# A change to a kernel

A Trainium2 kernel in raw Bass. Each change is traced through the code before it is run; then its result is given, and at the end why.

## The inputs

From the reference program:

~~~python
kernel_name = 'mk_gnn_preln_d4_gnn_r32_7f8534'
~~~

The reference program's inputs, by name, type and shape:

~~~text
x: float32 [3125, 256]
src: int32 [50000]
dst: int32 [50000]
edge_weight: float32 [50000]
L0_gnn_eps: float32 [1]
L0_gnn_W1: float32 [256, 256]
L0_gnn_b1: float32 [256]
L0_gnn_g1: float32 [256]
L0_gnn_be1: float32 [256]
L0_gnn_W2: float32 [256, 256]
L0_gnn_b2: float32 [256]
L0_gnn_g2: float32 [256]
L0_gnn_be2: float32 [256]
L1_gnn_W1: float32 [256, 256]
L1_gnn_b1: float32 [256]
L1_gnn_W2: float32 [512, 256]
L1_gnn_b2: float32 [256]
L1_gnn_Wl: float32 [512, 256]
L1_gnn_bl: float32 [256]
L1_gnn_root_idx: int32 [128]
L2_gnn_W: float32 [256, 256]
L2_gnn_b: float32 [256]
L3_gnn_W1: float32 [256, 1024]
L3_gnn_att_src1: float32 [4, 256]
L3_gnn_att_dst1: float32 [4, 256]
L3_gnn_b1: float32 [1024]
L3_gnn_gn_w: float32 [1024]
L3_gnn_gn_b: float32 [1024]
L3_gnn_gn_ms: float32 [1024]
L3_gnn_W2: float32 [1024, 256]
L3_gnn_att_src2: float32 [1, 256]
L3_gnn_att_dst2: float32 [1, 256]
L3_gnn_b2: float32 [256]
~~~

## The kernel

This version passes the check below. Parts that the changes do not touch are left out, as marked.

~~~python
from contextlib import ExitStack
import concourse.bass as bass
from concourse import mybir
ALU = mybir.AluOpType
ACT = mybir.ActivationFunctionType
F32 = mybir.dt.float32
BF16 = mybir.dt.bfloat16
# ... lines 8 to 13 stand in the diff
NB = N // Q
D = 256
KT = D // 128
E = 50000
EP = 128
# ... lines 19 to 27 left out
CT = WIDE // 128
ROWS = NB * 128
# ... lines 30 to 40 left out
HALF = [(0, 13), (13, 12)]
COLS = [nj * Q for j0, nj in HALF]
CHUNKS = [[(0, 4 * Q), (4 * Q, 4 * Q), (8 * Q, 4 * Q), (12 * Q, Q)], [(0, 4 * Q), (4 * Q, 4 * Q), (8 * Q, 4 * Q)]]
MGROUPS = [[(0, 4), (4, 4), (8, 4), (12, 1)], [(0, 4), (4, 4), (8, 4)]]
PAIRS_OF = [[(b, min(2, nj - b)) for b in range(0, nj, 2)] for j0, nj in HALF]
# ... lines 46 to 48 left out
PB = NB // PARTS
PW = PB * Q
LCHUNKS = [(0, 3 * Q), (3 * Q, 2 * Q)]
PUNITS = [(g, part) for g in range(len(SIZES)) for part in range(PARTS)]
def slots_of(units):
    slot, width, count, prior = [], [], [], []
    at, user, uses = 0, {}, [0] * 4
    for i, (g, part) in enumerate(units):
# ... lines 57 to 67 left out
        at = (at + w) % 4
    return slot, width, count, prior, uses
SLOT, WIDTH, COUNT, PRIOR, USES = slots_of(PUNITS)
LAYERS = 6
TS = 3
CS = 3
STEPS = 2 * HEADS
LCR = 6
HCR = 6
# ... lines 77 to 86 stand in the diff
    def value(self):
        return self.n if self.iv is None else self.iv * self.per + self.n
    def mark(self, ins):
        self.n += 1
        ins.then_inc(self.sem, 1)
    def join(self, but=0):
        self.eng.wait_ge(self.sem, self.value() - but)
# ... lines 94 to 104 left out
def gnn_stack(nc, x, src, dst, edge_weight, eps0, W01, b01, g01, be01, W02, b02, g02, be02,
              W11, b11, W12, b12, Wl1, bl1, root_idx, W2, b2, W31, as31, ad31, b31, gnw, gnb, gnms,
              W32, as32, ad32, b32, out):
    with ExitStack() as ctx:
        sems = {}
        def S(name):
            if name not in sems:
                sems[name] = ctx.enter_context(nc.semaphore(name))
            return sems[name]
        def sb(name, shape, dt=F32):
            return ctx.enter_context(nc.sbuf_tensor(name, shape, dt))
        pairs = nc.dram_tensor("pairs", (TRASH + (2 * SC + 1) * 128, 2), F32, kind="Internal").ap()
        wt_d = nc.dram_tensor("wt_d", (NB, 128, N), F32, kind="Internal").ap()
        ct_d = nc.dram_tensor("ct_d", (NB, 128, N), U16, kind="Internal").ap()
        uv_d = [nc.dram_tensor(f"uv{s}_d", (HEADS + 1, 2, COLS[s]), F32, kind="Internal").ap() for s in range(2)]
        WCH = [(h0 * Q + o, w) for h, (h0, nh) in enumerate(HALF) for o, w in CHUNKS[h]]
# ... lines 121 to 135 stand in the diff
        LW = COLS[0]
        HW = LW // 2 + 1
# ... lines 138 to 142 left out
        def stage_at(i):
            s, h = divmod(SLOT[i], 2)
            w = WSTF[s][:, h * 2 * PW:(h + WIDTH[i]) * 2 * PW]
            c = CSTF[s][:, h * PW:(h + WIDTH[i]) * PW].bitcast(U16)
# ... lines 147 to 153 stand in the diff
        pjunk = PT[:, 4 * D:4 * D + 4 * Q]
        LC = [R[:, TR * LW + s * HW:TR * LW + (s + 1) * HW].bitcast(U16) for s in range(LCR)]
# ... lines 156 to 159 left out
        yT = Fb[:, N:N + YR * 4 * Q].rearrange("p (s c) -> p s c", s=YR)
        aggT = [t[:, 0:2 * LW].rearrange("p (k c) -> p k c", k=KT) for t in (Xf, Fb)]
# ... lines 162 to 168 stand in the diff
        gst = wB[:, 0:CT * NYC * 6].rearrange("p (t c s) -> p t c s", t=CT, c=NYC)
# ... lines 170 to 175 left out
        cols = sb("cols", [128, 6, KT])
# ... lines 177 to 179 left out
        ones = sb("ones", [128, 128])
# ... lines 181 to 183 left out
        node = sb("node", [128, NB])
# ... lines 185 to 190 stand in the diff
        bst = sb("bst", [128, KT, 7, 6])
        mv = sb("mv", [128, CT, 2])
        aff = sb("aff", [128, 6, CT])
# ... lines 194 to 196 left out
        iota = ag[:, :, :].rearrange("p a f -> p (a f)")[:, 0:4 * Q]
# ... lines 198 to 250 left out
        ps = ctx.enter_context(nc.psum_tensor("ps", [128, 8, 512], F32))
# ... lines 252 to 255 left out
        NE = HALF[0][1]
        CBE = [(j, min(4, NE - j)) for j in range(0, NE, 4)]
        CBL = [(j, min(4, NB - j)) for j in range(NE, NB, 4)]
        QG = [(k, j, nj) for j, nj in CBL for k in range(KT)]
        EARLY = [(j, half) for j in range(NE) for half in range(2)]
# ... lines 261 to 267 stand in the diff
        EARLY_MAX = {}
        for j in range(14, NB):
            n0 = sum(len(v) for v in EARLY_MAX.values())
# ... lines 271 to 278 left out
        def items(k):
# ... lines 280 to 284 left out
            for c in range(nc_ + 1):
                if c < nc_:
                    seq += [("mid", c, co) for co in range(KT)]
                if c:
                    seq += [("bn", b0, nb) for b0, nb in PAIRS_OF[h] if 4 * (c - 1) <= b0 < 4 * c]
# ... lines 290 to 295 stand in the diff
        PLAN[1][0] = [2]
        for k in range(LAYERS):
            at = 1 if k + 1 < 4 else 2
# ... lines 299 to 302 left out
            if k == 1:
# ... lines 304 to 312 stand in the diff
            if k == 4:
# ... lines 314 to 320 left out
        for a_, (it, k) in enumerate(AUX):
# ... lines 322 to 325 left out
        EVA = [sum(4 if i % 2 == 0 else 3 for i in range(k)) for k in range(LAYERS + 1)]
        EVD = [3 * k for k in range(LAYERS + 1)]
# ... lines 328 to 341 left out
        base, total = {}, 0
        for stage_name, groups in (("hw", len(HW_SEQ)), ("y2", KT * len(NCH)), ("l0", len(JP)),
                                   ("h5", len(QG)), ("z3", NB)):
            base[stage_name] = total
# ... lines 346 to 351 stand in the diff
            half = k % 2
# ... lines 353 to 363 left out
        DQ = [(2, 0, 2 * Q), (2, 1, 0)]
# ... lines 365 to 384 left out
        LNP = [(0, 0, NB), (1, 0, NB)] + [(l,) + HALF[h] for l in (2, 3) for h in range(2)]
        LNAT = 9
        WLOADS = 25
        def lnpart(l, half):
            return l if l < 2 else 2 * l - 2 + half
        NCHH = [(HALF[h][0] * Q + o, w) for h in range(2) for o, w in CHUNKS[h]]
        colb = sb("colb", [128, 2 * KT])
        @block.sync
        def _(sp):
# ... lines 394 to 401 left out
            def features_in():
                for p0, p1 in PART:
# ... lines 404 to 410 stand in the diff
            sp.dma_start(pairs[TRASH:TRASH + (2 * SC + 1) * 128, :].rearrange("(p c) t -> p (c t)", p=128),
                         R[:, 0:2 * (2 * SC + 1)]).then_inc(S("zero_tail"), 16)
# ... lines 413 to 464 left out
            sp.wait_ge(S("deg_done"), len(PUNITS))
# ... lines 466 to 471 stand in the diff
                if q >= TS:
                    sp.wait_ge(S("l12_pe"), q - TS + 1)
                sp.dma_start(TL[q % TS][:, 0:w], wt_d[j, :, c0:c0 + w]).then_inc(S(f"t_in{q % TS}"), 16)
                if q in SCAN_AT:
                    m = SCAN_AT[q]
                    if m >= CS:
                        sp.wait_ge(S("cn_made"), m - CS + 1)
                    count_load(m, m % NB, m // NB)
            for q in range(4 * NB, 6 * NB):
# ... lines 481 to 490 stand in the diff
            def uv_rows(n, row, half, set_):
# ... lines 492 to 504 left out
            def result_out(p, i):
                y0 = first_of(p) + 1 + len(CHUNKS[p % 2])
                if y0 <= i < y0 + 2 * len(CHUNKS[p % 2]):
# ... lines 508 to 514 stand in the diff
                sp.wait_ge(S("l3_max"), len(EARLY) + r - LCR + 1)
# ... lines 516 to 578 left out
        def _(pool):
# ... lines 580 to 651 left out
            for k in range(NMG - 2, NMG):
# ... lines 653 to 658 stand in the diff
                    pool.wait_ge(S("l3_max"), r - ES + 1)
# ... lines 660 to 704 left out
        def _(pe):
# ... lines 706 to 779 left out
# ... lines 780 to 786 stand in the diff
                if what == "turn":
# ... lines 788 to 847 left out
            def aux_item(a):
# ... lines 849 to 851 left out
                if it == "norms":
                    pe.wait_ge(S("vsq_made"), 1)
                    for f in range(KT):
                        last = mm(ps[:, 7, 0:HEADS], ones[:, :], vsq[:, f, :], start=f == 0, stop=f == KT - 1)
# ... lines 856 to 861 stand in the diff
                    if kk in (0, KT):
# ... lines 863 to 877 stand in the diff
# ... lines 878 to 907 left out
            def early_scores(g):
# ... lines 909 to 915 left out
                for j in range(j0, j0 + nj):
                    for f in range(KT):
# ... lines 918 to 923 stand in the diff
                if layer == 0:
                    pe.wait_ge(S("ln_done"), NB + j + 1)
# ... lines 926 to 948 stand in the diff
                if k == 0:
                    if j == 0:
                        pe.wait_ge(S("aux_dve"), 1)
# ... lines 952 to 956 left out
# ... lines 957 to 962 stand in the diff
# ... lines 963 to 1071 left out
            def unit(q, rows):
# ... lines 1073 to 1086 left out
                if k < DPE:
                    if j == 0 and k:
                        pe.wait_ge(S("den_out"), k)
                    nb, first, at = DQ[half]
                    for c in range(4):
                        last = mm(ps[c * 32:(c + 1) * 32, 6, at:at + nb * Q], ones[0:Q, 0:32],
# ... lines 1093 to 1098 stand in the diff
                if q < NB:
# ... lines 1100 to 1153 left out
        def _(act):
# ... lines 1155 to 1162 left out
            for t in WSTF[1:] + CSTF[1:] + [PT[:, :]]:
                a(t[96:128, :], nothing.to_broadcast([32, t.shape[1]]), ACT.Copy).then_inc(S("stage_clear"), 1)
            for r in range(FIRST_ROUNDS):
                act.wait_ge(S(f"first_two{r % LAND}"), 32 * (r // LAND + 1))
# ... lines 1167 to 1179 stand in the diff
# ... lines 1180 to 1202 left out
            for i, (g, part) in enumerate(PUNITS):
# ... lines 1204 to 1207 left out
                for b in range(PB):
# ... lines 1209 to 1211 left out
                    a(cst[0:Q, b, 0:nb * Q], ps[0:Q, 5 + 2 * (n % 2), 0:nb * Q], ACT.Copy).then_inc(S("tr_ev"), 1)
                    if b == 0 and i:
                        plane_store(i - 1)
# ... lines 1215 to 1223 stand in the diff
                          bias=aff[:, 3, c:c + 1]).then_inc(S(bn + "_done"), 1)
# ... lines 1225 to 1236 left out
            act.wait_ge(S("deg_max"), 1)
# ... lines 1238 to 1244 stand in the diff
                    if c < 3:
                        dst, src_ = aggL[:, 0, o:o + w], ps[:, bank_of(0, c)[0], 0:w]
                        if k // 2 == 1:
                            a(dst, src_, ACT.Identity, bias=colb[:, 0:1]).then_inc(S("evA"), 1)
                        else:
                            a(dst, src_, ACT.Copy).then_inc(S("evA"), 1)
                    elif k // 2 == 1:
                        for f in range(KT):
# ... lines 1253 to 1259 stand in the diff
                if k == 3:
                    normalise(2, 0, H)
            for q in range(4 * NB, 6 * NB):
# ... lines 1263 to 1283 stand in the diff
                act.wait_ge(S("l3_a"), q + 1)
# ... lines 1285 to 1341 left out
        def _(dve):
            v_ = nc.vector
            tt, ts, stt, cp = v_.tensor_tensor, v_.tensor_scalar, v_.scalar_tensor_tensor, v_.tensor_copy
            link = Chain(dve, S("dve_chain"))
            v_.memset(dst_i[EFULL:ECC, ELAST:CW], N).then_inc(S("edge_pad"), 1)
            v_.memset(src_i[EFULL:ECC, ELAST:CW], EPAD).then_inc(S("edge_pad"), 1)
# ... lines 1348 to 1354 stand in the diff
                link(ts(tmp, tmp, ROUND, None, ALU.add))
# ... lines 1356 to 1379 left out
            dve.wait_ge(S("edge_pe"), 3)
# ... lines 1381 to 1387 stand in the diff
                if c == 0:
# ... lines 1389 to 1427 left out
            for t in range(NSC):
# ... lines 1429 to 1465 left out
                    stats_of(t - STAT0)
# ... lines 1467 to 1473 stand in the diff
                    for c, (n0, nn) in enumerate(NCHH):
# ... lines 1475 to 1483 left out
            for i, (g, part) in enumerate(PUNITS):
# ... lines 1485 to 1493 left out
                for c, (o, w) in enumerate(LCHUNKS):
# ... lines 1495 to 1508 left out
                    if c == 0:
                        if seen:
                            dve.wait_ge(S("diag"), seen)
# ... lines 1512 to 1522 stand in the diff
                    for c in range(KT):
                        dve.wait_ge(S("ring_ev"), base[y] + n + 1)
                        link.mark(v_.bn_stats(bst[:, c, m, :], buf[:, c, n0:n0 + nn]))
                        n += 1
                link.join()
# ... lines 1528 to 1534 stand in the diff
            link.join()
# ... lines 1536 to 1542 stand in the diff
            bn_affine("bn1", 1, 2, aff[:, 5, 0:KT], ALU.add)
# ... lines 1544 to 1571 left out
            def aux_in(a):
# ... lines 1573 to 1576 left out
                elif it[0] == "turn":
                    nj = CBE[it[1]][1]
                    if it[2] == KT:
                        cp(FE[:, :, 0:nj * Q], ps[:, 7, 0:KT * nj * Q].rearrange("p (k n) -> p k n", k=KT))\
# ... lines 1581 to 1591 stand in the diff
                elif it == "rootr1":
                    cp(rootr[0:Q, :], ps[0:Q, 7, 0:D]).then_inc(S("aux_dve"), 1)
                    dve.wait_ge(S("aux_dve"), a + 1)
# ... lines 1595 to 1616 left out
                    dve.sem_inc(S("bn_ready"), nb)
# ... lines 1618 to 1630 left out
                else:
# ... lines 1632 to 1638 left out
                    dve.sem_inc(S("aux_dve"), 1)
# ... lines 1640 to 1646 stand in the diff
                    dst, src_ = aggL[:, 1, o:o + w], ps[:, bank_of(1, c)[0], 0:w]
                    if k // 2 == 1:
                        ts(dst, src_, colb[:, 1:2], None, ALU.add).then_inc(S("evD"), 1)
# ... lines 1650 to 1657 left out
                for c, (o, w) in enumerate(CHUNKS[k % 2]):
                    t = aggL[:, 0, o:o + w] if c < 3 else aggL[:, :, o:o + w]
                    dve.wait_ge(S("evA"), EVA[k] + c + 1)
                    stt(t, t, 0.01, t, ALU.mult, ALU.max).then_inc(S("f3A"), 1)
# ... lines 1662 to 1674 stand in the diff
                    w = min(acc.shape[1], COLS[half] - o)
                    t, c = C16[m % CS][0:Q, o:o + w], acc[0:Q, 0:w]
                    if j:
# ... lines 1678 to 1685 stand in the diff
                dve.wait_ge(S("att_in"), 32)
# ... lines 1687 to 1733 left out
            for q in range(LAYERS * NB):
# ... lines 1735 to 1738 left out
                if q == 5 * NB + 7:
# ... lines 1740 to 1750 stand in the diff
                        dve.wait_ge(S("aux_pe"), 3)
# ... lines 1752 to 1756 left out
                    if a == LAST[4]:
# ... lines 1758 to 1769 stand in the diff
                if k == 5 and j in EARLY_MAX:
# ... lines 1771 to 2014 left out
def kernel(**inputs):
# ... lines 2016 to 2021 left out
    for name in _INS:
        a = _np.ascontiguousarray(inputs[name])
        arrays["in_" + name] = a
        args.append(nc.dram_tensor("in_" + name, a.shape, _mybir.dt.from_np(a.dtype), kind="ExternalInput").ap())
    args.append(nc.dram_tensor("out_0", (N, D), F32, kind="ExternalOutput").ap())
# ... lines 2027 to 2029 left out
~~~

## The check

Each version is built for the chip and then run in the instruction-level simulator with its race detector on. The run must end, and the outputs must be finite and agree with the reference within bounds. A version can fail by a data race, a semaphore race, a deadlock, NaN or inf, wrong values, a read of memory that it has not written, or a refusal by the build. The simulator fills memory that was never written with NaN and refuses most reads of bytes that still belong to an earlier tile.

## Change 1, to the kernel above

~~~diff
--- before.py
+++ after.py
@@ -8,6 +8,7 @@
 I32 = mybir.dt.int32
 U32 = mybir.dt.uint32
 U16 = mybir.dt.uint16
+F32R = mybir.dt.float32r
 AX_X = mybir.AxisListType.X
 N = 3125
 Q = 125
@@ -77,10 +78,14 @@
 TR = 4
 YR = 6
 LATER = 2
+RANKS = 16
+EXACT = 4096.0
 LN_EPS = 1e-5
 BN_EPS = 1e-5
 ROUND = 12582912.0
 CREDIT = 2
+BN_AT = {"bn1": 1, "bn2": 2}
+ROWS_OUT = (2, 20)
 class Chain:
     def __init__(self, eng, sem):
         self.eng, self.sem, self.n, self.iv, self.per = eng, sem, 0, None, 0
@@ -121,15 +126,20 @@
         wide_d = [nc.dram_tensor(f"wide{c}_d", (128, CT, w), F32, kind="Internal").ap() for c, (o, w) in enumerate(WCH)]
         den_d = [[nc.dram_tensor(f"den{a}{h}_d", (128, COLS[h] - 8 * Q), F32, kind="Internal").ap() for h in range(2)]
                  for a in range(2)]
+        hl_d = [nc.dram_tensor(f"{t}_d", (N, D), F32, kind="Internal").ap() for t in ("high", "low")]
         x_d = nc.dram_tensor("x_d", (Q, NB * D), F32, kind="Internal").ap()
         pair_rows = pairs[0:TRASH, :].rearrange("(i p c) t -> i p c t", p=128, c=ROW)
+        def pair_sb(name, shape):
+            at = -(-nc.sbuf_base // 32) * 32
+            plain = sb(name, shape)
+            return plain, nc.alloc_sbuf_tensor_at(name + "r", shape, F32R, offset=at)
         X = sb("X", [128, NB, D])
-        H = sb("H", [128, NB, D])
-        B = sb("B", [128, NB * D])
+        H, HR = pair_sb("H", [128, NB, D])
+        B, B_r = pair_sb("B", [128, NB * D])
         Fb = sb("Fb", [128, KT * N])
-        R = sb("R", [128, 4 * N])
+        R, R_r = pair_sb("R", [128, 4 * N])
         PT = sb("PT", [128, 4 * 4 * Q])
-        Bn = B[:, :].rearrange("p (j f) -> p j f", f=D)
+        Bn, BR = [t[:, :].rearrange("p (j f) -> p j f", f=D) for t in (B, B_r)]
         F = Fb[:, :].rearrange("p (k n) -> p k n", k=KT)
         G = R[:, 0:2 * N].rearrange("p (k n) -> p k n", k=KT)
         Xf, Hf = [t[:, :, :].rearrange("p j f -> p (j f)") for t in (X, H)]
@@ -147,7 +157,14 @@
             return w.rearrange("p (b c) -> p b c", b=PB), c.rearrange("p (b c) -> p b c", b=PB)
         aggL = R[:, 0:2 * LW].rearrange("p (k c) -> p k c", k=KT)
         C16 = [R[:, 2 * LW + s * HW:2 * LW + (s + 1) * HW].bitcast(U16) for s in range(CS)]
-        TL = [R[:, 2 * N + s * LW:2 * N + (s + 1) * LW] for s in range(TS)]
+        TW_ = LW + 1
+        TL, TLr = [[t[:, 2 * N + s * TW_:2 * N + (s + 1) * TW_] for s in range(TS)] for t in (R, R_r)]
+        UPPER = R[:, 2 * N + TS * TW_:2 * N + TS * TW_ + Q]
+        Bn0 = Fb[:, 0:HALF[0][1] * D].rearrange("p (j f) -> p j f", f=D)
+        F0 = HALF[0][1] * D
+        rest_c = Fb[0:RANKS, F0 + HW:F0 + HW + N // 2 + 1].bitcast(U16)
+        rest_b = Fb[0:RANKS, F0 + HW:F0 + HW + N // 2 + 1].bitcast(BF16)
+        picked = R[0:RANKS, 2 * LW + CS * HW:2 * LW + CS * HW + 2 * D]
         f2T = Fb[:, 0:2 * LW].rearrange("p (k c) -> p k c", k=KT)
         cnp = [[(0, Fb[:, 2 * LW:3 * LW])], [(0, Fb[:, 3 * LW:KT * N]), (11 * Q, PT[:, 1600:1600 + Q])]]
         tmp = [PT[:, s * 2 * D:(s + 1) * 2 * D] for s in range(2)]
@@ -162,7 +179,10 @@
         wA = sb("wA", [128, 5 * KT * D])
         w01, w02, w11 = [wA[:, k * KT * D:(k + 1) * KT * D].rearrange("p (k n) -> p k n", k=KT) for k in range(3)]
         w12 = wA[:, 3 * KT * D:5 * KT * D].rearrange("p (k n) -> p k n", k=2 * KT)
-        wB = sb("wB", [128, 4 * KT * D])
+        wB, wBr = pair_sb("wB", [128, 4 * KT * D])
+        rest_r = wBr[0:RANKS, 2 * KT * D:3 * KT * D]
+        rest_f = rest_r.bitcast(F32)
+        rest_t = PT[0:RANKS, 4 * D:4 * D + 4 * Q]
         wl1 = wB[:, 0:2 * KT * D].rearrange("p (k n) -> p k n", k=2 * KT)
         w2, w2T = [wB[:, k * KT * D:(k + 1) * KT * D].rearrange("p (k n) -> p k n", k=KT) for k in (2, 3)]
         NYC = len(CHUNKS[0]) + len(CHUNKS[1])
@@ -185,6 +205,8 @@
         pick = sb("pick", [128, NB])
         norm = sb("norm", [128, NB])
         cnn = sb("cnn", [128, NB])
+        sel = sb("sel", [128, 12])
+        sel_u = sb("sel_u", [128, 2], U32)
         rootc = sb("rootc", [128, KT])
         rootr = sb("rootr", [128, D])
         ald = sb("ald", [128, NB, HEADS])
@@ -261,7 +283,13 @@
         LATE = [(j, half) for half in range(2) for j in range(NE, NB)]
         ES = 3
         HE = [len(EARLY[i::ES]) if i < ES else 0 for i in range(HCR)]
-        EB = [t.bitcast(U16) for t in (Fb[:, 2 * LW:2 * LW + HW], wB[:, 0:HW], R[:, TR * LW + LCR * HW:TR * LW + (LCR + 1) * HW])]
+        S1 = TR * LW + (LCR + 1) * HW
+        most = R[:, S1:S1 + 2 * NB]
+        ladder = [R[:, S1 + 2 * NB + i * (16 + NB):S1 + 2 * NB + (i + 1) * (16 + NB)] for i in range(2)]
+        S2 = S1 + 2 * NB + 2 * (16 + NB)
+        flag, rank, named, junk = [R[:, S2 + i * NB:S2 + (i + 1) * NB] for i in range(4)]
+        idp = R[:, S2 + 4 * NB:S2 + 4 * NB + RANKS]
+        EB = [t.bitcast(U16) for t in (Fb[:, F0:F0 + HW], wB[:, 0:HW], R[:, TR * LW + LCR * HW:TR * LW + (LCR + 1) * HW])]
         macc0 = [PT[:, 0:LW], wA[:, 0:COLS[1]]]
         FE = wA[:, COLS[1]:COLS[1] + KT * 4 * Q].rearrange("p (k n) -> p k n", k=KT)
         EARLY_S = {13: 0, 15: 1, 17: 2, 18: 3}
@@ -290,6 +318,7 @@
             return seq
         SCAN = 2 * NB
         SCAN_AT = {7 + n * 4 // 3: n for n in range(SCAN)}
+        DONE = [(k + 1) * NB + max(k - 3, 0) for k in range(LAYERS)]
         AUX = [("w2T", None)] + [("root1", None), ("rootr1", None)]
         PLAN = [[[] for j in range(NB)] for k in range(LAYERS + 1)]
         PLAN[0][NB - 1] = [1]
@@ -304,9 +333,9 @@
                 AUX.append(("rootr2", None))
                 PLAN[2][at].append(len(AUX) - 1)
             if k == 2:
-                for h in range(2):
-                    AUX.append((("sums", h), None))
-                    PLAN[3][at + h].append(len(AUX) - 1)
+                for n, it in enumerate(("ranks", "ids")):
+                    AUX.append((it, None))
+                    PLAN[3][9 + n].append(len(AUX) - 1)
             if k == 3:
                 AUX.append(("norms", None))
                 PLAN[4][10].append(len(AUX) - 1)
@@ -346,6 +375,8 @@
             total += groups
         def bank_of(f, c):
             return (f * 3 + c, 0) if c < 3 else (6, f * Q)
+        def cast_of(n):
+            return n + n // NB
         def ev_acts(k):
             return 4 if k % 2 == 0 else 3
         def results(k):
@@ -404,7 +435,7 @@
                     sp.dma_start(X[p0:p1, :, :], x.rearrange("(j p) f -> p j f", p=Q)[p0:p1]).then_inc(S("x_in"), 16)
                 sp.dma_start(idx_i[:, 0:1], root_idx[0:1].partition_broadcast(128)).then_inc(S("idx_in"), 16)
                 sp.dma_start(small[:, 0:1], eps0.partition_broadcast(128)).then_inc(S("idx_in"), 16)
-                sp.dma_start(w01[:, :, :], W01.rearrange("(k p) n -> p k n", p=128)).then_inc(S("w01_in"), 16)
+                sp.dma_start(w01[:, :, :], W01.rearrange("(k p) n -> p k n", p=128)).then_inc(S("idx_in"), 16)
             sp.wait_ge(S("zero_made"), 1)
             flat = pairs[0:TRASH, :].rearrange("(i p r c) t -> i p r (c t)", p=128, r=ZR, c=ROW // ZR)
             zero = R[:, 0:2 * ROW // ZR].unsqueeze(1).to_broadcast([128, ZR, 2 * ROW // ZR])
@@ -466,6 +497,12 @@
             def count_load(m, j, half):
                 c0, w = HALF[half][0] * Q, COLS[half]
                 sp.dma_start(C16[m % CS][:, 0:w], ct_d[j, :, c0:c0 + w]).then_inc(S(f"c16_in{m % CS}"), 16)
+            def rows_out(half):
+                j0, nj = HALF[half]
+                sp.wait_ge(S("bn_ready"), NB + j0 + nj)
+                for t, rows in zip(hl_d, (BR, HR)):
+                    sp.dma_start(t.rearrange("(j p) f -> p j f", p=Q)[:, j0:j0 + nj, :], rows[0:Q, j0:j0 + nj, :].bitcast(F32))\
+                        .then_inc(S("high_low"), 16)
             for q in range(4 * NB):
                 k, j = divmod(q, NB)
                 c0, w = HALF[k % 2][0] * Q, COLS[k % 2]
@@ -481,10 +518,12 @@
                 k, j = divmod(q, NB)
                 n = q - 4 * NB
                 if n >= CS:
-                    sp.wait_ge(S("cast"), n - CS + 1)
+                    sp.wait_ge(S("cast"), cast_of(n - CS) + 1)
                 else:
                     sp.wait_ge(S("cn_made"), SCAN)
                 count_load(SCAN + n, j, k % 2)
+                if n in ROWS_OUT:
+                    rows_out(ROWS_OUT.index(n))
             def lc_load(r, j, half):
                 sp.dma_start(LC[r % LCR][:, 0:COLS[half]], ct_d[j, :, HALF[half][0] * Q:HALF[half][0] * Q + COLS[half]])\
                     .then_inc(S(f"lc_in{r % LCR}"), 16)
@@ -508,7 +547,7 @@
                     y_store(p, (i - y0) // KT, (i - y0) % KT)
                 if p < STEPS - 2 and i == first_of(p) - 1:
                     uv_rows(p + 2, p // 2 + 1, p % 2, 0)
-            sp.wait_ge(S("l12_pe"), 6 * NB)
+            sp.wait_ge(S("l12_pe"), DONE[5])
             for r in range(LCR):
                 lc_load(r, *LATE[r])
             for r in range(LCR, len(LATE)):
@@ -653,6 +692,20 @@
                 first_two(k)
                 last_two(k)
                 pool.sem_inc(S("rounds_done"), 1)
+            pool.wait_ge(S("t_in0"), 16)
+            for s in range(TS):
+                g.memset(TLr[s][:, LW:TW_].bitcast(F32), 0.0).then_inc(S("pool_consts"), 1)
+            link(g.memset(UPPER, 1.0))
+            g.affine_select(out=UPPER, in_=UPPER, compare_op=ALU.is_gt, fill=0.0, base=0, pattern=[[1, Q]],
+                            channel_multiplier=-1).then_inc(S("pool_consts"), 1)
+            pool.wait_ge(S("rest_made"), 2)
+            pool.wait_ge(S("l12_pe"), 4 * NB)
+            by_place, by_node = [bass.IndirectOffsetOnAxis(ap=sel_u[0:RANKS, i:i + 1], axis=0) for i in range(2)]
+            pool.indirect_dma_start(rest_c[:, 0:N], None, ct_d.rearrange("b p n -> (b p) n"), by_place)\
+                .then_inc(S("picked"), 16)
+            pool.wait_ge(S("high_low"), 64)
+            for i in range(2):
+                pool.indirect_dma_start(picked[:, i * D:(i + 1) * D], None, hl_d[i], by_node).then_inc(S("picked_hl"), 16)
             pool.wait_ge(S("aux_pe"), LAST[3] + 1)
             for r, (j, half) in enumerate(EARLY):
                 if r >= ES:
@@ -780,7 +833,7 @@
             pe.wait_ge(S("merged"), NSC)
             pe.wait_ge(S("ln_done"), 1 * NB)
             pe.wait_ge(S("eps_made"), 1)
-            pe.wait_ge(S("w01_in"), 16)
+            pe.wait_ge(S("idx_in"), 48)
             for n, (what, g, x_) in enumerate(HW_SEQ):
                 j, nj = CB[g]
                 ring_wait("hw", n)
@@ -856,6 +909,12 @@
                     for f in range(CT):
                         last = mm(ps[:, 7, HEADS:HEADS + 1], ones[:, :], vsb[:, f:f + 1], start=f == 0, stop=f == CT - 1,
                                   skip_group_check=True)
+                elif it == "ranks":
+                    pe.wait_ge(S("pool_consts"), 8 + TS)
+                    pe.wait_ge(S("rest_made"), 1)
+                    last = mm(ps[0:Q, 7, 0:1], UPPER[0:Q, :], ladder[1][0:Q, 15 + NB:16 + NB], start=True, stop=True)
+                elif it == "ids":
+                    last = mm(ps[0:RANKS, 7, 0:1], idp[0:Q, :], ones[0:Q, 0:1], start=True, stop=True)
                 elif it[0] == "turn":
                     g, kk = it[1], it[2]
                     j0, nj = CBE[g]
@@ -863,15 +922,8 @@
                         pe.wait_ge(S("ln_done"), 3 * NB + j0 + nj)
                     for n, f in enumerate(range(KT) if kk == KT else [kk]):
                         for m in range(nj):
-                            last = tr(ps[:, 7, (n * nj + m) * Q:(n * nj + m + 1) * Q], Bn[0:Q, j0 + m, f * 128:(f + 1) * 128],
+                            last = tr(ps[:, 7, (n * nj + m) * Q:(n * nj + m + 1) * Q], Bn0[0:Q, j0 + m, f * 128:(f + 1) * 128],
                                       ident[0:Q, 0:Q])
-                elif it[0] == "sums":
-                    pe.wait_ge(S("cn_made"), (it[1] + 1) * NB)
-                    for o, acc in cnp[it[1]]:
-                        for b in range(min(acc.shape[1], COLS[it[1]] - o) // Q):
-                            at = o // Q + b
-                            last = mm(ps[0:Q, 7, at:at + 1], acc[0:Q, b * Q:(b + 1) * Q], ones[0:Q, 0:1],
-                                      start=True, stop=True, skip_group_check=True)
                 elif it == "rootr1" or it == "rootr2":
                     pe.wait_ge(S("rootb"), 1 if it == "rootr1" else 2)
                     w = w12 if it == "rootr1" else wl1
@@ -918,6 +970,42 @@
                         last = mm(ps[0:Q, 6, j * 2 * HEADS:(j + 1) * 2 * HEADS], FE[:, f, (j - j0) * Q:(j - j0 + 1) * Q],
                                   va[:, f, :], start=f == 0, stop=f == KT - 1, skip_group_check=True)
                 last.then_inc(S("ald_mm"), 1)
+            def bank_free(k, f, c):
+                bank = bank_of(f, c)[0]
+                if bank == 6 or f == 0:
+                    pe.wait_ge(S("evA"), EVA[k - 1] + (c + 1 if bank < 6 else ev_acts(k - 1)))
+                else:
+                    pe.wait_ge(S("evD"), EVD[k - 1] + c + 1)
+                if bank == 6 and k == 4:
+                    pe.wait_ge(S("cn_made"), SCAN + 1)
+            def source_sums(j):
+                if j == 3:
+                    pe.wait_ge(S("cn_made"), SCAN)
+                    pe.wait_ge(S("evA"), EVA[3])
+                for b in range(max(2 * j - 6, 0), min(2 * j - 4, NB)):
+                    half = int(b >= HALF[1][0])
+                    at = (b - HALF[half][0]) * Q
+                    o, acc = [(o, acc) for o, acc in cnp[half] if o <= at][-1]
+                    mm(ps[0:Q, 6, 2 * D - 32 + b:2 * D - 31 + b], acc[0:Q, at - o:at - o + Q], ones[0:Q, 0:1],
+                       start=False, stop=True, skip_group_check=True)
+            def count_unit(k, j, u, pair, jj, rows):
+                pe.wait_ge(S("cast"), u - 4 * NB + 1)
+                for f in range(KT):
+                    for i, part in enumerate(pair):
+                        for c, (o, w) in enumerate(CHUNKS[k % 2]):
+                            bank, at = bank_of(f, c)
+                            if c == 3:
+                                at, w = f * (Q + 1), Q + 1
+                            if j == 0 and i == 0:
+                                bank_free(k, f, c)
+                            last = mm(ps[:, bank, at:at + w], part[0:rows, jj, f * 128:(f + 1) * 128],
+                                      TLr[u % TS][0:rows, o:o + w], start=j == 0 and i == 0 and at == 0,
+                                      stop=j == NB and i == 1, skip_group_check=c == 3)
+                last.then_inc(S("l12_pe"), 1)
+            def rest_unit(k):
+                pe.wait_ge(S("rest_made"), 3)
+                kept = [rest_r[:, i * D:(i + 1) * D].unsqueeze(1) for i in range(2)]
+                count_unit(k, NB, DONE[k] - 1, kept, 0, RANKS)
             def step_unit(q):
                 k, j = divmod(q, NB)
                 layer, half = divmod(k, 2)
@@ -926,23 +1014,18 @@
                 elif layer == 1:
                     pe.wait_ge(S("bn_ready"), j + 1)
                 else:
-                    pe.wait_ge(S("ln_done"), 2 * NB + j + 1)
-                if layer < 2:
-                    pe.wait_ge(S(f"t_in{q % TS}"), 16 * (q // TS + 1))
-                else:
-                    pe.wait_ge(S("cast"), q - 4 * NB + 1)
-                    j0, nj = HALF[half]
-                    if j0 <= j < j0 + nj:
-                        pe.wait_ge(S("minus"), j + 1)
+                    pe.wait_ge(S("bn_ready"), NB + j + 1)
+                    count_unit(k, j, 4 * NB + cast_of(q - 4 * NB), (BR, HR), j, Q)
+                    return
+                pe.wait_ge(S(f"t_in{q % TS}"), 16 * (q // TS + 1))
+                if k == 3:
+                    source_sums(j)
                 rows = Bn if layer == 1 else H
                 for f in range(KT):
                     for c, (o, w) in enumerate(CHUNKS[half]):
                         bank, at = bank_of(f, c)
                         if j == 0 and k:
-                            if bank == 6 or f == 0:
-                                pe.wait_ge(S("evA"), EVA[k - 1] + (c + 1 if bank < 6 else ev_acts(k - 1)))
-                            else:
-                                pe.wait_ge(S("evD"), EVD[k - 1] + c + 1)
+                            bank_free(k, f, c)
                         last = mm(ps[:, bank, at:at + w], rows[0:Q, j, f * 128:(f + 1) * 128], TL[q % TS][0:Q, o:o + w],
                                   start=j == 0 and at == 0, stop=j == NB - 1, skip_group_check=c == 3)
                 last.then_inc(S("l12_pe"), 1)
@@ -957,6 +1040,8 @@
             for q in range(LAYERS * NB):
                 step_unit(q)
                 k, j = divmod(q, NB)
+                if k >= 4 and j == NB - 1:
+                    rest_unit(k)
                 if k == 5 and j in EARLY_S:
                     early_scores(EARLY_S[j])
                 for a in PLAN[k][j]:
@@ -1093,6 +1178,7 @@
                                   TT[q % TR][0:Q, c * nb * Q:(c + 1) * nb * Q],
                                   start=j == 0 and first == 1, stop=j == NB - 1, skip_group_check=True)
                 last.then_inc(S("l3_pe"), 1)
+            pe.wait_ge(S("ln_done"), 4 * NB + HALF[0][1])
             prelude_first(0, "l3_max", len(EARLY) + len(LATE) // 2, 0, macc0)
             for q in range(STEPS * NB):
                 unit(q, Bn)
@@ -1167,13 +1253,18 @@
                 act.sem_inc(S("early_ok"), 1)
                 act.wait_ge(S(f"last_two{r % LAND}"), 32 * (r // LAND + 1))
                 act.sem_inc(S("early_ok"), 1)
-            def normalise(l, half, dst):
+            def spread(l, half):
                 p = lnpart(l, half)
                 act.wait_ge(S("ln_var"), p + 1)
                 j0, nj = LNP[p][1:]
                 a(lns[0:Q, 4, j0:j0 + nj], lns[0:Q, 3, j0:j0 + nj], ACT.Sqrt).then_inc(S("ln_std"), 1)
                 act.wait_ge(S("ln_aff"), p + 1)
-                for j in range(j0, j0 + nj):
+            def normalise(l, half, dst):
+                spread(l, half)
+                j0, nj = LNP[lnpart(l, half)][1:]
+                normal_rows(dst, j0, j0 + nj)
+            def normal_rows(dst, j0, j1):
+                for j in range(j0, j1):
                     a(dst[0:Q, j, :], X[0:Q, j, :], ACT.Relu,
                       scale=lns[0:Q, 4, j:j + 1], bias=lns[0:Q, 5, j:j + 1]).then_inc(S("ln_done"), 1)
             normalise(0, 0, H)
@@ -1215,9 +1306,9 @@
             plane_store(len(PUNITS) - 1)
             act.wait_ge(S("deg_done"), len(PUNITS))
             def normalise_features(bn, src_, buf):
-                act.wait_ge(S(bn + "_var"), 1)
-                a(aff[:, 1, 0:KT], aff[:, 0, 0:KT], ACT.Sqrt).then_inc(S(bn + "_std"), 1)
-                act.wait_ge(S(bn + "_aff"), 1)
+                act.wait_ge(S("bn_var"), BN_AT[bn])
+                a(aff[:, 1, 0:KT], aff[:, 0, 0:KT], ACT.Sqrt).then_inc(S("bn_std"), 1)
+                act.wait_ge(S("bn_aff"), BN_AT[bn])
                 for n0, nn in NCH:
                     for c in range(KT):
                         a(buf[:, c, n0:n0 + nn], src_[:, c, n0:n0 + nn], ACT.Relu, scale=aff[:, 2, c:c + 1],
@@ -1238,7 +1329,7 @@
             a(norm[0:Q, :], norm[0:Q, :], ACT.Sqrt).then_inc(S("deg_std"), 1)
             normalise(1, 0, H)
             def evac_f0(k):
-                act.wait_ge(S("l12_pe"), (k + 1) * NB)
+                act.wait_ge(S("l12_pe"), DONE[k])
                 if k:
                     act.wait_ge(S("aux_pe"), LAST[k - 1] + 1)
                 for c, (o, w) in enumerate(CHUNKS[k % 2]):
@@ -1253,7 +1344,8 @@
                             last = a(aggL[:, f, o:o + w], ps[:, 6, f * Q:(f + 1) * Q], ACT.Identity, bias=colb[:, f:f + 1])
                         last.then_inc(S("evA"), 1)
                     else:
-                        a(aggL[:, :, o:o + w], ps[:, 6, 0:KT * Q].rearrange("p (k q) -> p k q", k=KT), ACT.Copy)\
+                        e = Q + k // 4
+                        a(aggL[:, :, o:o + w], ps[:, 6, 0:KT * e].rearrange("p (k q) -> p k q", k=KT)[:, :, 0:Q], ACT.Copy)\
                             .then_inc(S("evA"), 1)
             for k in range(1, 4):
                 evac_f0(k - 1)
@@ -1263,21 +1355,36 @@
                 n = q - 4 * NB
                 k, j = divmod(q, NB)
                 w = COLS[k % 2]
-                m = SCAN + n
+                u, m = 4 * NB + cast_of(n), SCAN + n
+                j0, nj = HALF[k % 2]
                 act.wait_ge(S(f"c16_in{m % CS}"), 16 * (m // CS + 1))
-                act.wait_ge(S("l12_pe"), q - TS + 1)
-                a(TL[q % TS][0:Q, 0:w], C16[m % CS][0:Q, 0:w], ACT.Copy).then_inc(S("cast"), 1)
+                if j0 <= j < j0 + nj:
+                    act.wait_ge(S("minus"), j + 1)
+                act.wait_ge(S("l12_pe"), u - TS + 1)
+                a(TLr[u % TS][0:Q, 0:w], C16[m % CS][0:Q, 0:w], ACT.Copy).then_inc(S("cast"), 1)
                 if j == 2:
                     evac_f0(k - 1)
                 if n == LNAT:
-                    normalise(2, 1, H)
+                    spread(2, 1)
+                if LNAT <= n < LNAT + 4:
+                    j0 = HALF[1][0] + 3 * (n - LNAT)
+                    normal_rows(H, j0, j0 + 3)
+                if j == NB - 1:
+                    act.wait_ge(S("rest_made"), 3)
+                    act.wait_ge(S("l12_pe"), u + 1 - TS + 1)
+                    c0 = HALF[k % 2][0] * Q
+                    a(TLr[(u + 1) % TS][0:RANKS, 0:w], rest_b[:, c0:c0 + w], ACT.Copy).then_inc(S("cast"), 1)
                 if n == NB + 5:
                     act.wait_ge(S("aux_dve"), NORMS + 1)
                     a(kb[:, 1, 0:HEADS], kb[:, 0, 0:HEADS], ACT.Sqrt).then_inc(S("norms_sqrt"), 1)
                 if n == NB + LNAT + 1:
-                    normalise(3, 0, Bn)
+                    spread(3, 0)
+                if NB + LNAT < n <= NB + LNAT + len(CBE):
+                    j0, nj = CBE[n - NB - LNAT - 1]
+                    normal_rows(Bn0, j0, j0 + nj)
             evac_f0(5)
             normalise(3, 1, Bn)
+            normal_rows(Bn, 0, NE)
             def exp_unit(q):
                 k, j = divmod(q, NB)
                 w = COLS[k % 2]
@@ -1348,7 +1455,7 @@
             v_.memset(wgt_c[EFULL:ECC, ELAST:CW], 0.0).then_inc(S("edge_pad"), 1)
             v_.memset(R[:, 0:2 * ROW // ZR], 0.0).then_inc(S("zero_made"), 1)
             link.mark(v_.memset(later[:, :, :], 0.0))
-            v_.memset(ones[:, :], 1.0).then_inc(S("ones_made"), 1)
+            link.mark(v_.memset(ones[:, :], 1.0))
             def block_of(out_, in_i, tmp):
                 link(cp(out_, in_i))
                 link(ts(tmp, out_, 1.0 / Q, 0.5 / Q - 0.5, ALU.mult, ALU.add))
@@ -1381,7 +1488,7 @@
             ts(bneed[0:1, :], ps[0:1, 7, 0:ECC], 1.0, None, ALU.add).then_inc(S("need_made"), 1)
             dve.wait_ge(S("pool_consts"), 7)
             link.mark(cp(bminf[0:1, :], ps[0:1, 7, ECC:2 * ECC]))
-            dve.wait_ge(S("ones_made"), 1)
+            link.join()
             dve.wait_ge(S("stage_clear"), 1)
             def same(t, c):
                 k = key[:, t * SC + c:t * SC + c + 1]
@@ -1467,7 +1574,7 @@
                 if t == STAT0 + NB:
                     ln_scale(0, 0)
                 if t == STAT0 + 2 + NB:
-                    dve.wait_ge(S("idx_in"), 32)
+                    dve.wait_ge(S("idx_in"), 48)
                     link(cp(small[:, 4:5], idx_i[:, 0:1]))
                     link.mark(ts(small[:, 5:6], small[:, 0:1], 1.0, None, ALU.add))
                     ts(pick[:, :], node[:, :], small[:, 4:5], None, ALU.is_equal).then_inc(S("pick_made"), 1)
@@ -1512,11 +1619,11 @@
                         v_.tensor_reduce(out=degp[0:Q, part, j0:j0 + nb], in_=rows[0:Q, 0:nb, :, 1],
                                          axis=AX_X, op=ALU.add).then_inc(S("deg_done"), 1)
             def bn_affine(bn, g_, be, centre, op):
-                dve.wait_ge(S(bn + "_std"), 1)
+                dve.wait_ge(S("bn_std"), BN_AT[bn])
                 link(v_.reciprocal(aff[:, 1, 0:KT], aff[:, 1, 0:KT]))
                 link(tt(aff[:, 2, 0:KT], aff[:, 1, 0:KT], cols[:, g_, :], ALU.mult))
                 link(tt(aff[:, 4, 0:KT], aff[:, 2, 0:KT], centre, ALU.mult))
-                tt(aff[:, 3, 0:KT], cols[:, be, :], aff[:, 4, 0:KT], op).then_inc(S(bn + "_aff"), 1)
+                tt(aff[:, 3, 0:KT], cols[:, be, :], aff[:, 4, 0:KT], op).then_inc(S("bn_aff"), 1)
             def bn_stats(y, bn, buf, g_, be):
                 n = 0
                 for m, (n0, nn) in enumerate(NCH):
@@ -1528,7 +1635,7 @@
                 for c in range(KT):
                     link.mark(v_.bn_aggr(mv[:, c, :], bst[:, c, :, :].rearrange("p m s -> p (m s)")))
                 link.join()
-                ts(aff[:, 0, 0:KT], mv[:, 0:KT, 1], BN_EPS, None, ALU.add).then_inc(S(bn + "_var"), 1)
+                ts(aff[:, 0, 0:KT], mv[:, 0:KT, 1], BN_EPS, None, ALU.add).then_inc(S("bn_var"), 1)
                 bn_affine(bn, g_, be, mv[:, 0:KT, 0], ALU.subtract)
             dve.wait_ge(S("l0_ev"), NL0)
             sum_stats(*last_sum)
@@ -1536,7 +1643,7 @@
             for c in range(KT):
                 link.mark(v_.bn_aggr(mv[:, c, :], bst1[:, c, :, :].rearrange("p m s -> p (m s)")))
             link.join()
-            ts(aff[:, 0, 0:KT], mv[:, 0:KT, 1], BN_EPS, None, ALU.add).then_inc(S("bn1_var"), 1)
+            ts(aff[:, 0, 0:KT], mv[:, 0:KT, 1], BN_EPS, None, ALU.add).then_inc(S("bn_var"), 1)
             dve.wait_ge(S("w_in"), 16 * WLOADS)
             link(tt(aff[:, 5, 0:KT], mv[:, 0:KT, 0], cols[:, 0, :], ALU.add))
             link(tt(aff[:, 5, 0:KT], cols[:, 0, :], aff[:, 5, 0:KT], ALU.subtract))
@@ -1581,11 +1688,10 @@
                             .then_inc(S("aux_dve"), 1)
                     else:
                         cp(FE[:, it[2], 0:nj * Q], ps[:, 7, 0:nj * Q]).then_inc(S("aux_dve"), 1)
-                elif it[0] == "sums":
-                    j0, nj = HALF[it[1]]
-                    link(tt(cnn[0:Q, j0:j0 + nj], ps[0:Q, 7, 0:nj], norm[0:Q, j0:j0 + nj], ALU.subtract))
-                    link(tt(cnn[0:Q, j0:j0 + nj], cnn[0:Q, j0:j0 + nj], norm[0:Q, j0:j0 + nj], ALU.mult))
-                    dve.sem_inc(S("aux_dve"), 1)
+                elif it == "ranks":
+                    rank_rows()
+                elif it == "ids":
+                    rank_ids()
                 elif it == "root1":
                     root_row(ps[:, 7, 0:KT], True)
                     dve.sem_inc(S("aux_dve"), 1)
@@ -1640,7 +1746,7 @@
                     for m in range(nb):
                         stats_of(j0 + m)
             def evac_f1(k):
-                dve.wait_ge(S("l12_pe"), (k + 1) * NB)
+                dve.wait_ge(S("l12_pe"), DONE[k])
                 if k:
                     dve.wait_ge(S("aux_pe"), LAST[k - 1] + 1)
                 for c, (o, w) in enumerate(CHUNKS[k % 2][0:3]):
@@ -1662,13 +1768,16 @@
             def own_counts(q):
                 k, j = divmod(q, NB)
                 j0, nj = HALF[k % 2]
+                m = SCAN + q - 4 * NB
                 if j0 <= j < j0 + nj:
-                    dve.wait_ge(S("cast"), q - 4 * NB + 1)
-                    dg = TL[q % TS][0:Q, (j - j0) * Q:(j - j0 + 1) * Q]
+                    dve.wait_ge(S(f"c16_in{m % CS}"), 16 * (m // CS + 1))
+                    dg = C16[m % CS][0:Q, (j - j0) * Q:(j - j0 + 1) * Q]
                     tt(dg, dg, ident[0:Q, 0:Q], ALU.subtract).then_inc(S("minus"), 1)
             def scan_tile(m):
                 half, j = divmod(m, NB)
+                w = COLS[half]
                 dve.wait_ge(S(f"c16_in{m % CS}"), 16 * (m // CS + 1))
+                link.mark(v_.tensor_reduce(out=most[0:Q, m:m + 1], in_=C16[m % CS][0:Q, 0:w], axis=AX_X, op=ALU.max))
                 if j:
                     dve.wait_ge(S("cn_made"), m)
                 for o, acc in cnp[half]:
@@ -1678,8 +1787,68 @@
                         last = stt(c, t, norm[0:Q, j:j + 1], c, ALU.mult, ALU.add)
                     else:
                         last = ts(c, t, norm[0:Q, j:j + 1], None, ALU.mult)
+                link.join()
                 last.then_inc(S("cn_made"), 1)
+            def heavy_flags():
+                dve.wait_ge(S("t_in0"), 16)
+                for t in ladder:
+                    link.mark(v_.memset(t[0:Q, 0:16], 0.0))
+                link.mark(ts(named[0:Q, :], node[0:Q, :], 1.0, None, ALU.add))
+                link(tt(flag[0:Q, :], most[0:Q, 0:NB], most[0:Q, NB:2 * NB], ALU.max))
+                link(ts(flag[0:Q, :], flag[0:Q, :], EXACT, None, ALU.is_gt))
+                link(cp(ladder[0][0:Q, 16:], flag[0:Q, :]))
+                for i, by in enumerate((1, 2, 4, 8, 16)):
+                    t = ladder[i % 2][0:Q, :]
+                    link(tt(ladder[1 - i % 2][0:Q, 16:], t[:, 16:], t[:, 16 - by:16 + NB - by], ALU.add))
+                dve.sem_inc(S("rest_made"), 1)
+            def rank_rows():
+                link(stt(rank[0:Q, :], ladder[1][0:Q, 16:], ps[0:Q, 7, 0:1], flag[0:Q, :], ALU.add, ALU.mult))
+                for r in range(RANKS):
+                    link(stt(junk[0:Q, :], rank[0:Q, :], r + 1.0, named[0:Q, :], ALU.is_equal, ALU.mult,
+                             accum_out=idp[0:Q, r:r + 1]))
+                dve.sem_inc(S("aux_dve"), 1)
+            def rank_ids():
+                c = [sel[0:RANKS, i:i + 1] for i in range(5)]
+                link.mark(ts(c[0], ps[0:RANKS, 7, 0:1], 0.5, None, ALU.is_ge))
+                link(ts(c[1], ps[0:RANKS, 7, 0:1], 1.0, 0.0, ALU.subtract, ALU.max))
+                dve.sem_inc(S("aux_dve"), 1)
+                link(ts(c[2], c[1], 1.0 / Q, 0.5 / Q - 0.5, ALU.mult, ALU.add))
+                link(ts(c[2], c[2], ROUND, None, ALU.add))
+                link(ts(c[2], c[2], ROUND, None, ALU.subtract))
+                link.mark(stt(sel_u[0:RANKS, 0:1], c[2], 128.0 - Q, c[1], ALU.mult, ALU.add))
+                link.mark(cp(sel_u[0:RANKS, 1:2], c[1]))
+                for g, (n0, nn) in enumerate(NCHH):
+                    link.mark(ts(sel[0:RANKS, 5 + g:6 + g], c[1], float(n0), None, ALU.subtract))
+                link.join()
+                dve.sem_inc(S("rest_made"), 1)
+            def rest_counts(g):
+                n0, w = NCHH[g]
+                dve.wait_ge(S("picked"), 16)
+                c, t = rest_c[:, n0:n0 + w], rest_t[:, 0:w]
+                link(stt(t, iota[0:RANKS, 0:w], sel[0:RANKS, 5 + g:6 + g], c, ALU.is_equal, ALU.subtract))
+                link(cp(rest_r[:, 0:w], t))
+                link(tt(rest_b[:, n0:n0 + w], rest_f[:, 0:w], t, ALU.subtract))
+            def rest_rows():
+                dve.wait_ge(S("picked_hl"), 32)
+                link(ts(rest_r, picked, sel[0:RANKS, 0:1], None, ALU.mult))
+                dve.sem_inc(S("rest_made"), 1)
+            def split_rows(half, n):
+                b0, nb = PAIRS_OF[half][n]
+                j0 = HALF[half][0] + b0
+                dve.wait_ge(S("l12_pe"), 3 * NB + HALF[0][1] if half == 0 else 4 * NB)
+                dve.wait_ge(S("ln_done"), 2 * NB + j0 + nb)
+                rows = H[0:Q, j0:j0 + nb, :]
+                link(cp(BR[0:Q, j0:j0 + nb, :], rows))
+                link(tt(HR[0:Q, j0:j0 + nb, :], rows, BR[0:Q, j0:j0 + nb, :].bitcast(F32), ALU.subtract))
+                dve.sem_inc(S("bn_ready"), nb)
+            def sums_in():
+                dve.wait_ge(S("l12_pe"), 3 * NB + 16)
+                link(tt(cnn[0:Q, :], ps[0:Q, 6, 2 * D - 32:2 * D - 32 + NB], norm[0:Q, :], ALU.subtract))
+                tt(cnn[0:Q, :], cnn[0:Q, :], norm[0:Q, :], ALU.mult).then_inc(S("cn_made"), 1)
             def add_bias(j):
+                if j == 0:
+                    dve.wait_ge(S("cn_made"), SCAN + 1)
+                dve.wait_ge(S("ln_done"), 2 * NB + HALF[0][1] if j < HALF[0][1] else 3 * NB)
                 link.mark(stt(X[0:Q, j, :], bcs[0:Q, 3, :], cnn[0:Q, j:j + 1], X[0:Q, j, :], ALU.mult, ALU.add))
             def attention_columns():
                 dve.wait_ge(S("w31_in"), 16)
@@ -1740,11 +1909,11 @@
                     norm_factors()
                 if k and j == (2 if k >= 4 else 0):
                     evac_f1(k - 1)
-                if q + 1 >= 4 * NB and q + 1 < LAYERS * NB:
-                    own_counts(q + 1)
+                if 4 * NB <= q + 2 < LAYERS * NB:
+                    own_counts(q + 2)
                 for a in PLAN[k][j]:
                     aux_in(a)
-                    if AUX[a][0] == "norms" or AUX[a][0][0] in ("turn", "sums"):
+                    if AUX[a][0] in ("norms", "ranks", "ids") or AUX[a][0][0] == "turn":
                         continue
                     if a == LAST[1]:
                         link(v_.tensor_reduce(out=small[:, 28:30], in_=rootp[:, :, :], axis=AX_X, op=ALU.add))
@@ -1758,12 +1927,20 @@
                         ln_scale(3, 0)
                 if q in SCAN_AT:
                     scan_tile(SCAN_AT[q])
-                if k == 3 and j >= NB - HALF[0][1]:
-                    dve.wait_ge(S("ln_done"), 2 * NB + HALF[0][1])
-                    add_bias(j - (NB - HALF[0][1]))
-                if k == 4 and j >= NB - HALF[1][1]:
-                    dve.wait_ge(S("ln_done"), 3 * NB)
-                    add_bias(HALF[1][0] + j - (NB - HALF[1][1]))
+                if q == 3 * NB:
+                    heavy_flags()
+                if k == 3 and HALF[0][1] <= j < HALF[0][1] + len(PAIRS_OF[0]):
+                    split_rows(0, j - HALF[0][1])
+                if k == 3 and j == NB - 3:
+                    sums_in()
+                if k == 4:
+                    if 10 <= j < 10 + len(PAIRS_OF[1]):
+                        split_rows(1, j - 10)
+                    add_bias(j)
+                    if 16 <= j < 16 + len(NCHH):
+                        rest_counts(j - 16)
+                    if j == NB - 1:
+                        rest_rows()
                 if k == 5 and j in EARLY_S:
                     score_scales(*CBE[EARLY_S[j]], EARLY_S[j] + 1)
                     dve.sem_inc(S("asc_made"), 1)
~~~

### Trace

1. Hunks in order.
- Constants: F32R, RANKS=16, EXACT=4096, BN_AT, ROWS_OUT=(2,20).
- `hl_d` in DRAM; `pair_sb` gives F32R twins of H, B, R, wB.
- TL slots grow to TW_=1626. New views: UPPER, `Bn0`, `rest_c`, `rest_b`, `picked`, `rest_r` (wB), `rest_t` (PT), `sel`, `sel_u`, `most`, `ladder`, `flag`..`idp`. EB[0] moves to `F0`.
- Plan: "sums" become "ranks" and "ids"; `DONE`, `cast_of`.
- SP: `w01_in` folded into `idx_in`; `rows_out`. Pool: pad memsets, UPPER, indirect gathers.
- PE: `bank_free`, `source_sums` (bank 6), `count_unit`, `rest_unit`. ACT: split normalisation, F32R casts, rest casts. DVE: merged bn semaphores, U16 `own_counts`, flags, ranks, `split_rows`, `sums_in`, `rest_counts`, `rest_rows`.

2. Do the R views fit? LW=1625, HW=813, R has 12500 columns. TL ends at 6250+3*1626=11128 and UPPER at 11253. `picked` is 5689..6201, above C16 (3250..5689) and below TL. S1=6500+7*813=12191; `most` ends 12241, the ladders 12323, four rows of 25 end 12423, `idp` ends 12439. EB[2] is 11378..12191. All disjoint at the same time; LC covers UPPER only after `l12_pe` reaches DONE[5].

3. Fb: f2T 0..3250, cnp 3250..6250, Bn0 0..3328, EB[0] 3328..4141, rest_c 4141..5704. Does the gather hit live cnp? Pool waits `l12_pe` 4*NB, and the last `source_sums` is at k=3, j=15 (b=24). Is Bn0 over live f2T? ACT writes it from n=35, after `ln_var` of part (3,0), which needs the k=4 rows finished. Its readers are the turns of step 5, before step 5 is evacuated.

4. Merged semaphores. `idx_in` receives three increments of 16, and both printed waiters ask for 48, the full total. `bn_var`, `bn_std`, `bn_aff` are waited at 1, then 2, and each second increment lies behind the first hand-shake. `ones` is marked in the chain, then `link.join()` covers it. Hidden waiters on old names cannot be read.

5. `pool_consts`: DVE waits 7 earlier; three pad memsets and the affine_select give 11 = 8+TS, PE's value. The pads (column 1625 of each slot) are untouched by DMA loads or casts of at most 1625 columns, so the zeros last.

6. Bank 6 in step 3. Half 1 has three chunks, so step 3 itself never writes it. `source_sums` uses columns 480..504 with start=False. Are their bits clear? Step 2's f=0, c=3 matmul had start=True at column 0; by the Trainium skill's PSUM page that clears the whole bank on written quadrants, and only columns 0..249 were then written. So each sum overwrites. At j=3 PE waits `evA` EVA[3]=11, which ends ACT's bank read. DVE reads at `l12_pe` 3*NB+16, after all sums; PE returns to bank 6 at step 4 only after `cn_made` 51. No collision.

7. Count units. Each bank starts at j=0, i=0, at=0. In bank 6, f=1 sits at 126 without start, after f=0 cleared the bits, so it overwrites first. Widths are 500 and 126; 12Q+126=1626 is in the slot. ACT's evacuation uses e=125+1 for k=4 and drops the extra column.

8. Unit numbers. n=0..24 give u=100..124, the rest unit is DONE[4]-1=125, n=25 gives u=126, and the last rest is 151=DONE[5]-1. PE waits `cast` 26 for u=125, and ACT's rest cast is the 26th. ACT waits `l12_pe` u-2 each time, so slot u%3 is free. SP waits `cast_of(n-3)+1` for a C16 slot. These agree.

9. `own_counts` is now U16 in place: could count 0 minus 1 wrap? The subtraction also appears as `- norm` in cnn, and the same counts feed attention, which suggests that self edges are included; the builder of ct_d is left out. ACT waits `minus` j+1 before its cast. DVE at q=98 needs c16 of n=0, loaded after `l12_pe` 97 and `cn_made` 50, both reachable.

10. Splits. Half 0 (k=3, j=13..19, seven pairs) overwrites B rows 0..12 after `l12_pe` 88, when PE has read them. Half 1 (k=4, j=10..15, six pairs) waits `l12_pe` 100 and `ln_done` from ACT n=9..12. Could DVE block at j=10 before `ln_scale(2,1)`? ACT waits for that scale at n=9, after issuing ten casts; PE then stops after unit j=9, so auxiliary work feeding it already had to lie at j<=9, and `aux_in` precedes `split_rows`. PE's row 13 arrives in time.

11. Rest path. `rows_out` at n=2 and n=20 gives `high_low` 64; n=20 needs DVE j=15, which by then calls no c16. Pool gathers, DVE `rest_rows` at j=24 raises `rest_made` to 3, ACT casts, PE multiplies. DVE at j=24 waits for neither that cast nor the rest unit, so no cycle.

12. Rank arithmetic. Five ladder steps end in `ladder[1]`, inclusive prefixes; UPPER keeps j>p, so PE adds earlier partitions. `rank` is 1-based for flagged rows; `idp` sums node+1. Row b*128+p = node+3b matches `128.0 - Q`. Unused ranks gather row 0 and `sel` 0 zeroes their rows. `rest_counts`: t = ident-count, `rest_f - t` is count minus its rounded value, right in sign.

13. Does `scan_tile` free C16 before its new reduce ends? `join` stands after the last stt, so it does not hold that increment. The reduce is earlier in VectorE's strict FIFO queue, and for j>=1 a `cn_made` wait lies between. The Trainium skill describes VectorE's pipeline as draining before the next op starts, so the earlier read is over.

14. `rest_r` covers wB columns 1024..1535, which is w2. Is w2 dead at k=4? w2T is built early, but result matmuls are left out. `iota` in `ag` is likewise reused late, its overwriters unseen. Neither can be shown faulty.

15. Final rows: PE waits `ln_done` 4*NB+13, matching `normal_rows(Bn, 0, NE)`. DMA reads of B and H end before `rest_made` 3, which ACT awaits before those writes.

16. No printed fault is found. The riskiest new accesses are `rest_r` over w2 and the bank 6 sums; the latter closes with `pe.wait_ge(S("evA"), EVA[3])` and `cn_made` SCAN+1. The former rests on omitted lines. The forecast is a pass, with the remainder on wrong values or a race.

Verdict before the run: it passes the check (chance of passing: 72 in 100).

### Result

The version passed the check. It also gave the right result on a Trainium2 chip.

## Why change 1 passed

A near version read memory that it had not written, or went out of bounds:

~~~text
RuntimeError: Attempt to read data for sbuf tensor B (id: 9) accessed memory that's potentially conflicting with
  - Br_50 (line 135, 
~~~

From that version to this one (the hunks that bear on the fault; 5 others are left out):

~~~diff
--- before.py
+++ after.py
@@ -182,5 +182,5 @@
         wB, wBr = pair_sb("wB", [128, 4 * KT * D])
         rest_r = wBr[0:RANKS, 2 * KT * D:3 * KT * D]
-        rest_f = wB[0:RANKS, 2 * KT * D:3 * KT * D]
+        rest_f = rest_r.bitcast(F32)
         rest_t = PT[0:RANKS, 4 * D:4 * D + 4 * Q]
         wl1 = wB[:, 0:2 * KT * D].rearrange("p (k n) -> p k n", k=2 * KT)
@@ -501,7 +501,7 @@
                 j0, nj = HALF[half]
                 sp.wait_ge(S("bn_ready"), NB + j0 + nj)
-                for t, rows in zip(hl_d, (Bn, H)):
-                    sp.dma_start(t.rearrange("(j p) f -> p j f", p=128)[0:Q, j0:j0 + nj, :], rows[0:Q, j0:j0 + nj, :])\
-                        .then_inc(S("hl_out"), 16)
+                for t, rows in zip(hl_d, (BR, HR)):
+                    sp.dma_start(t.rearrange("(j p) f -> p j f", p=Q)[:, j0:j0 + nj, :], rows[0:Q, j0:j0 + nj, :].bitcast(F32))\
+                        .then_inc(S("high_low"), 16)
             for q in range(4 * NB):
                 k, j = divmod(q, NB)
@@ -695,5 +695,5 @@
             pool.wait_ge(S("t_in0"), 16)
             for s in range(TS):
-                g.memset(TL[s][:, LW:TW_], 0.0).then_inc(S("pool_consts"), 1)
+                g.memset(TLr[s][:, LW:TW_].bitcast(F32), 0.0).then_inc(S("pool_consts"), 1)
             link(g.memset(UPPER, 1.0))
             g.affine_select(out=UPPER, in_=UPPER, compare_op=ALU.is_gt, fill=0.0, base=0, pattern=[[1, Q]],
@@ -1839,5 +1840,5 @@
                 rows = H[0:Q, j0:j0 + nb, :]
                 link(cp(BR[0:Q, j0:j0 + nb, :], rows))
-                link(tt(HR[0:Q, j0:j0 + nb, :], rows, Bn[0:Q, j0:j0 + nb, :], ALU.subtract))
+                link(tt(HR[0:Q, j0:j0 + nb, :], rows, BR[0:Q, j0:j0 + nb, :].bitcast(F32), ALU.subtract))
                 dve.sem_inc(S("bn_ready"), nb)
             def sums_in():
~~~

The easiest place to break is the F32R twins: `pair_sb` puts a second tensor, such as "Br", over the bytes of `B`. The message shows the rule: a read under the name `B` is refused where the bytes potentially conflict with the twin `Br_50`.

In `split_rows` the high part is written through the twin, `cp(BR[0:Q, j0:j0 + nb, :], rows)`. The near version then subtracted `Bn[0:Q, j0:j0 + nb, :]`, the plain `B` view, and its `rows_out` also read `Bn` and `H`. The subtraction comes first, as `rows_out` waits for `bn_ready` behind it, so it is likely the read refused; the message does not print the reading line.

This version reads `BR[0:Q, j0:j0 + nb, :].bitcast(F32)` and sends `rows[0:Q, j0:j0 + nb, :].bitcast(F32)` from `(BR, HR)`. Writer and reader are then one tensor and only the dtype changes. `rest_f = rest_r.bitcast(F32)` and the memset of `TLr[s][:, LW:TW_].bitcast(F32)` do the same for `wB` and `R`. Those two alone were not run.

The address was the same under both names, and the failure shown is the checker's refusal. Whether the near version harms a chip is not run.

The trace in hindsight. The forecast was right, but no step tests the real risk: which name wrote the bytes and which name reads them. Step 10 follows `split_rows` only for timing, and step 12 uses `rest_f` without asking who wrote it.

No printed number proves false. Recounted: `most` to `idp` ends at 12439, EVA[3] is 11, DONE[4] is 126 and DONE[5] is 152, and `pool_consts` reaches 11.

Step 13 quotes draining "before the next op starts", yet the Trainium skill adds that an op not held starts earlier, so that closure is weak. Steps 9, 10 and 14 rested on left-out lines (how `ct_d` is built, where `ln_scale(2, 1)` stands, the last use of `w2`). The pass leaves no visible fault there.

To carry over. When a change lays a second tensor of another dtype over the same SBUF bytes, check that each read uses the tensor that last wrote them, with `bitcast` for the other dtype.
